# A change to a kernel

A Trainium2 kernel in raw Bass. Each change is traced through the code before it is run; then its result is given, and at the end why.

## The inputs

The reference program's inputs, by name, type and shape:

~~~text
L0_attn_x: float32 [8, 512, 128]
L0_attn_gamma: float32 [128]
L0_attn_beta: float32 [128]
L0_attn_w_ih: float32 [768, 128]
L0_attn_w_hh: float32 [768, 256]
L0_attn_b_ih: float32 [768]
L0_attn_b_hh: float32 [768]
L0_attn_w_out: float32 [128, 256]
L0_attn_b_out: float32 [128]
L0_ffn_gate_W: float32 [8, 128]
L0_ffn_gate_b: float32 [8]
L0_ffn_wi_W: float32 [512, 128]
L0_ffn_wi_b: float32 [512]
L0_ffn_wo_W: float32 [128, 512]
L0_ffn_wo_b: float32 [128]
L0_ffn_lora_A: float32 [8, 4, 128]
L0_ffn_lora_B: float32 [8, 512, 4]
L1_attn_W_in: float32 [1040, 128]
L1_attn_b_in: float32 [1040]
L1_attn_in_ln_w: float32 [128]
L1_attn_in_ln_b: float32 [128]
L1_attn_W_out: float32 [128, 256]
L1_attn_out_ln_w: float32 [128]
L1_attn_out_ln_b: float32 [128]
L1_attn_smear_factor: float32 [16]
L1_attn_log_scale: float32 [16]
L1_ffn_w_gate: int32 [384, 128]
L1_ffn_w_up: int32 [384, 128]
L1_ffn_w_down: int32 [128, 384]
~~~

## The kernel

This version passes the check below. Parts that the changes do not touch are left out, as marked.

~~~python
from contextlib import ExitStack
import concourse.bass as bass
from concourse import mybir
F32 = mybir.dt.float32
BF16 = mybir.dt.bfloat16
FP16 = mybir.dt.float16
I32 = mybir.dt.int32
U32 = mybir.dt.uint32
ALU = mybir.AluOpType
ACT = mybir.ActivationFunctionType
AX = mybir.AxisListType
P = 128
B, S, D = 8, 512, 128
NT = S // P
H = 256
HC = H // P
F, E, R = 512, 8, 4
FC = F // P
HEADS, DH = 16, 16
DE = HEADS * DH
# ... lines 21 to 23 left out
NEG_BIG = -1e10
U = 4
NSTEP = HC * B
GS = P // B
NG = S // GS
class Signal:
    def __init__(self, sem, per=1, credit=0):
        self.sem, self.per, self.credit = sem, per, credit
    def value(self, eng, b, k=None):
        v = b * self.per + (self.credit + (self.per if k is None else k))
        return v if isinstance(v, int) else eng.snap(v)
    def before(self, eng, b):
        return self.value(eng, b, 0)
def build(nc, x_d, gamma_d, beta_d, w_ih_d, w_hh_d, b_ih_d, b_hh_d, w_out_d, b_out_d,
# ... lines 38 to 40 left out
    top = ExitStack()
    with top:
        def sb(ctx, name, shape, dt=F32):
            return ctx.enter_context(nc.sbuf_tensor(name, shape, dt))
        X = sb(top, "X", [P, NT * B, D])
        by_sequence = X[:, :, :].rearrange("p (t b) d -> p t b d", b=B)
        MV = sb(top, "MV", [P, B * NT, 2])
        RR = sb(top, "RR", [P, B * NT])
        half = sb(top, "half", [P, B * NT])
        eps = sb(top, "eps", [P, NT])
        ident = sb(top, "ident", [P, P])
        identb = sb(top, "identb", [P, P], BF16)
        identh = sb(top, "identh", [P, P], FP16)
        winT = sb(top, "winT", [P, 4 * DE + HEADS])
# ... lines 55 to 64 left out
        bqk = sb(top, "bqk", [P, 4])
        ilw = sb(top, "ilw", [P, 1])
        ilb = sb(top, "ilb", [P, 1])
# ... lines 68 to 70 left out
        bvpy = sb(top, "bvpy", [P, 2 * DE + HEADS])
        olw = sb(top, "olw", [P, D])
        olb = sb(top, "olb", [P, D])
        iota_e = sb(top, "iota_e", [P, E, R])
        hs8 = sb(top, "hs8", [8, 6])
        qsc = sb(top, "qsc", [P, 6])
# ... lines 77 to 86 stand in the diff
        def x_moments(dve, s_t, m, st, mv, kept):
            with dve.Fori(0, NT) as k:
                for b in range(B):
                    dve.bn_stats(s_t[:, b, :], X[:, bass.ds(dve.snap(k * B + b), 1), :].rearrange("p o d -> p (o d)")).then_inc(st.sem, 1)
# ... lines 91 to 95 left out
        def by_sequences(first, last):
            return lambda x: x.rearrange("p (t b) -> p t b", b=B)[:, :, first:last]
        def token_scales(pool, tmp, step, view, done=0):
            var, tmp, rr, power = view(MV[:, :, 1]), view(tmp[:, :]), view(RR[:, :]), view(half[:, :])
            pool.tensor_scalar(tmp, var, 1.0 + EPS, EPS * EPS, ALU.mult, ALU.add).then_inc(step, 1)
            pool.wait_ge(step, done + 1)
            pool.tensor_tensor(rr, tmp, power, ALU.pow).then_inc(step, 1)
# ... lines 103 to 115 left out
        XM = sb(gru_scope, "XM", [P, NG + 2, D])
# ... lines 117 to 142 left out
        loads_x = signal("loads_x", 16)
        loads_f = signal("loads_second_layer")
        loads_late = signal("loads_late")
# ... lines 146 to 149 left out
        ctx = ExitStack()
        with ctx:
# ... lines 152 to 215 left out
            def _(pool):
# ... lines 217 to 226 left out
                pool.affine_select(out=ident[:, :], in_=ident[:, :], compare_op=ALU.not_equal, fill=1.0, base=0,
                                   pattern=[[-1, P]], channel_multiplier=1).then_inc(consts.sem, 1)
                pool.affine_select(out=sel8[:, :], in_=sel8[:, :], compare_op=ALU.is_ge, fill=0.0, base=0,
                                   pattern=[[1, P]], channel_multiplier=-DH).then_inc(consts.sem, 1)
                pool.wait_ge(consts.sem, 10)
                pool.tensor_copy(identb[:, :], ident[:, :]).then_inc(consts.sem, 1)
                pool.affine_select(out=sel8[:, :], in_=sel8[:, :], compare_op=ALU.is_ge, fill=0.0, base=DH - 1,
                                   pattern=[[-1, P]], channel_multiplier=DH).then_inc(consts.sem, 1)
                pool.memset(brow[:, :], 0.0).then_inc(consts.sem, 1)
# ... lines 236 to 241 stand in the diff
                pe.wait_ge(loads_hh.sem, 16)
                for bank, chunks in enumerate(([(c, 0) for c in range(4)], [(c, 1) for c in range(4)],
                                               [(4, 0), (5, 0), (4, 1), (5, 1)])):
                    for i, (c, kc) in enumerate(chunks):
# ... lines 246 to 300 left out
            def _(dve):
# ... lines 302 to 355 left out
                dve.tensor_tensor(BP[:, :, 2], BR[:, :], BP[:, :, 1], ALU.subtract).then_inc(bias_v.sem, 1)
                dve.wait_ge(high_w.sem, 1)
                dve.scalar_tensor_tensor(flat(W2), flat(whhT), S_gru, flat(W1), ALU.mult, ALU.subtract).then_inc(low_w.sem, 1)
                dve.wait_ge(high_w.sem, 2)
# ... lines 360 to 366 stand in the diff
        ctx = ExitStack()
        with ctx:
# ... lines 369 to 373 left out
            HR = sb(ctx, "HR", [P, 2, NSTEP])
# ... lines 375 to 384 left out
            pZ = PS[:, 2:4, :]
            pN = PS[:, 4:6, :]
# ... lines 387 to 394 stand in the diff
            y_hi = Signal(y_high.sem, 1, 1)
# ... lines 396 to 402 stand in the diff
            hexp = Signal(kept_a.sem, 1, 2)
            hv = Signal(reduced.sem, 1, 4)
            hv_ps = Signal(high_w.sem, 1, 2)
            wsc = Signal(sc_v.sem, 1, 8)
# ... lines 407 to 495 left out
                def value(v):
                    return v if isinstance(v, int) else eng.snap(v)
# ... lines 498 to 544 left out
            def _(sp):
# ... lines 546 to 564 left out
                sp.dma_start(hs8[:, 0:2], smear_d.rearrange("(c h) -> h c", c=2),
                             allow_slow_non_contiguous=True).then_inc(loads_late.sem, 16)
                sp.dma_start(hs8[:, 2:4], log_scale_d.rearrange("(c h) -> h c", c=2),
                             allow_slow_non_contiguous=True).then_inc(loads_late.sem, 16)
                sp.wait_ge(loads_x.sem, loads_x.before(sp, GS))
# ... lines 570 to 584 stand in the diff
                    _, m, r_t, r_s = sets[i]
                    pool.wait_ge(mv[i].sem, mv[i].value(pool, u))
                    pool.tensor_tensor(r_t[:, :], m[:, 1:2], eps[:, 0:1], ALU.add).then_inc(rs[i].sem, 1)
# ... lines 588 to 622 left out
                def product(gate, p, k, state, mc, kc, W, part):
                    bank, g = gates[gate]
                    w = (HC * g + mc) * P
                    at = (mc * U + k) * B
                    return pe.matmul(bank[:, p, at:at + B], W[:, kc, w:w + P], state[:, part, kc, :],
                                     start=False, stop=True, skip_group_check=True)
# ... lines 629 to 1127 left out
        KM, KF = 99, 102
        NG4 = HEADS // 4
        STACK_DMAS = 13
        SINGLES, PAIRS, ALL4 = ((0,), (1,), (2,), (3,)), ((0, 1), (2, 3)), ((0, 1, 2, 3),)
        ITEMS = (SINGLES, SINGLES, PAIRS, ALL4)
        FIRST = (0, 4, 8, 10, 11)
        NI = FIRST[-1]
        SLOTS = NI * NG4
        ctx = ExitStack()
        with ctx:
# ... lines 1138 to 1140 left out
            QS = sb(ctx, "QS", [P, 2, HEADS, S], BF16)
            KS = sb(ctx, "KS", [P, 2, HEADS, S], BF16)
            VV = sb(ctx, "VV", [P, 2, NT, HEADS, 32])
            SP = sb(ctx, "SP", [P, 2, NT, DE])
            PT = sb(ctx, "PT", [P, 2, 4, S])
            XN = sb(ctx, "XN", [P, NT, D])
            XT = sb(ctx, "XT", [P, 2, S])
            QF = sb(ctx, "QF", [P, 2, S])
            KF_ = sb(ctx, "KF_", [P, 2, S])
            KK = sb(ctx, "KK", [P, 2, S])
            PQ = sb(ctx, "PQ", [P, 2, 3, S], BF16)
            PK = sb(ctx, "PK", [P, 2, 3, S], BF16)
            RES = sb(ctx, "RES", [P, S])
            YB = sb(ctx, "YB", [P, NT, HEADS])
            SG = sb(ctx, "SG", [P, NT, HEADS])
            PR = sb(ctx, "PR", [P, NT, HEADS])
# ... lines 1157 to 1163 stand in the diff
            QA = sb(ctx, "QA", [P, NT, 4, 32], BF16)
            OT = sb(ctx, "OT", [P, S])
# ... lines 1166 to 1171 left out
            rta = sb(ctx, "rta", [P, B * NT])
            sets = []
# ... lines 1174 to 1183 stand in the diff
            p_x = PS[:, 0:2, :]
            p_e = PS[:, 2:4, :]
            p_o = PS[:, 4, :]
            p_m = PS[:, 5, :]
            p_a = PS[:, 6, :]
            p_b = PS[:, 7, :]
# ... lines 1190 to 1196 stand in the diff
            aaggr = signal("att_x_aggr", NT)
            arst = signal("att_rstd_steps", 2)
            xn = signal("xn_ready", NT)
            xnT_ps = signal("xnT_ps")
            xnT = signal("xnT_ready")
            y_ps = signal("y_ps")
            yb = signal("yb_ready")
            th = signal("gate_tanh_ready")
            sg = signal("gate_sigmoid_ready")
            qk_ps = signal("qk_ps", 4)
# ... lines 1207 to 1213 stand in the diff
            sp_ = signal("silu_ready", NT)
            pos_ps = signal("pos_ps")
            ka = signal("ka_ready", 5)
            kaT_ps = signal("kaT_ps")
            kaT = signal("kaT_ready")
            q_out = signal("q_parts_to_dram", 16 * 2)
            k_out = signal("k_parts_to_dram", 16 * 2)
# ... lines 1221 to 1277 left out
            dt = signal("downT_kept")
            out_ps = signal("down_ps")
# ... lines 1280 to 1303 stand in the diff
                            (None if before is None else (before, 1 - p, g + NG4)) if g < 0 else
                            (None if after is None else (after, 1 - p, g - NG4)))
# ... lines 1306 to 1333 left out
            def _(sp):
                def project(b, p):
                    at = slice(b, b + 1) if isinstance(b, int) else bass.ds(b, 1)
                    one = lambda ap: ap.rearrange("o a n -> (o a) n") if len(ap.shape) == 3 else ap.rearrange("o s a n -> (o s) a n")
# ... lines 1338 to 1344 stand in the diff
                    sp.dma_start(one(ad[at]), KAT[:, :]).then_inc(a_out.sem, 16)
                    if not (isinstance(b, int) and b < 2):
                        sp.wait_ge(e_ps.sem, sp.snap(b * (NI * NG4) - NI * NG4))
                    sp.wait_ge(q_out.sem, q_out.value(sp, b))
# ... lines 1349 to 1355 stand in the diff
                    sp.dma_start(KS[96:KF, p, :, :], one(ad[at]).rearrange("(h r) n -> r h n", r=6)).then_inc(stack_in[p].sem, 16)
# ... lines 1357 to 1366 stand in the diff
                        project(sp.snap(q * 2 + p), p)
                for b in range(B):
                    sp.wait_ge(x4.sem, b + 1)
                    sp.dma_start(out_d[b].rearrange("(t p) d -> p t d", p=P), by_sequence[:, :, b, :]).then_inc(stored.sem, 16)
                sp.wait_ge(stored.sem, 16 * B)
# ... lines 1372 to 1398 stand in the diff
                    pool.wait_ge(arst.sem, arst.value(pool, b))
# ... lines 1400 to 1422 stand in the diff
                    if i == 24 and b + 1 < B:
                        scales(b + 1)
                def nothing(*_):
                    pass
                def scale(b, i):
# ... lines 1428 to 1462 left out
                def f_add(b):
                    x = by_sequence[:, :, b, :]
                    pool.wait_ge(f_n1.sem, NT * (b + 1))
                    pool.tensor_tensor(x, x, FN[:, b % 2, :, :], ALU.add).then_inc(x4.sem, 1)
# ... lines 1467 to 1473 stand in the diff
                        output(*last, 10)
                    if i == 2:
                        output(*last, 32)
# ... lines 1477 to 1489 left out
            def _(pe):
                def project_qk(b, p, i):
                    first = isinstance(b, int) and b == 0
                    if i == 3:
                        if not first:
                            pe.wait_ge(sp_.sem, 3 if isinstance(b, int) and b == 1 else sp_.value(pe, b, -5))
                        pe.wait_ge(xn.sem, xn.value(pe, b))
                        for t in range(NT):
                            last = pe.transpose(p_b[:, t * P:(t + 1) * P], XN[:, t, :], ident[:, :])
                        last.then_inc(xnT_ps.sem, 1)
                    if i == 6:
                        if not first:
                            pe.wait_ge(sp_.sem, 4 if isinstance(b, int) and b == 1 else sp_.value(pe, b, -4))
                        pe.wait_ge(xnT.sem, xnT.value(pe, b))
                        p_y = p_a[:, 0:NT * HEADS].rearrange("p (t h) -> p t h", t=NT)
                        for t in range(NT):
                            last = pe.matmul(p_y[:, t, :], XT[:, p, t * P:(t + 1) * P], winT[:, 4 * DE:], start=True, stop=True)
                        last.then_inc(y_ps.sem, 1)
                    for c in {6: (0,), 8: (1,), 9: (2,), 10: (3,)}.get(i, ()):
                        if c == 1:
                            pe.wait_ge(yb.sem, yb.value(pe, b))
                        if c >= 2:
                            pe.wait_ge(qk.sem, qk.value(pe, b, c - 1))
                        pe.matmul(PS[:, 7 - c % 2, :], winT[:, c * P:(c + 1) * P], XT[:, p, :],
# ... lines 1514 to 1521 stand in the diff
                        for k in range(t + 1):
                            last = pe.matmul(p_p[:, t, :], (tri if k == t else ones)[:, :], SG[:, k, :],
                                             start=(k == 0), stop=(k == t))
                        if t == NT - 1:
                            last.then_inc(pos_ps.sem, 1)
                    if i == 21:
                        pe.wait_ge(qk.sem, qk.value(pe, b))
                        pe.wait_ge(ka.sem, ka.value(pe, b))
                        p_k = p_a.bitcast(BF16)[0:HEADS * 6, 0:S]
# ... lines 1531 to 1536 stand in the diff
                            if b == 0:
                                pe.wait_ge(bv.sem, 8)
                            if before is None:
# ... lines 1540 to 1581 left out
                def rows_of_maxima(b, p, g, k, in_use):
                    if k == 7:
# ... lines 1584 to 1586 left out
                        for t in range(NT):
# ... lines 1588 to 1596 stand in the diff
                    max_item(b, p, g, it, n)
# ... lines 1598 to 1680 left out
                def turn_out(b):
# ... lines 1682 to 1686 left out
                    for t in range(NT):
                        last = pe.transpose(p_out(b)[:, t * P:(t + 1) * P], DT[:, t * P:(t + 1) * P], ident[:, :])
                    last.then_inc(out_ps.sem, 1)
                def beside_last(i):
# ... lines 1691 to 1697 stand in the diff
                    if i < B:
# ... lines 1699 to 1720 left out
            def _(act):
                act.activation(warm[:, :], half[:, 0:1], ACT.Tanh).then_inc(warmed.sem, 1)
                act.wait_ge(acon2.sem, 1)
                def project_qk(b, p, i):
                    first = isinstance(b, int) and b == 0
                    if i == 4:
                        act.wait_ge(xnT_ps.sem, xnT_ps.value(act, b))
# ... lines 1728 to 1734 stand in the diff
                                           bias=bqs[:, c:c + 1]).then_inc(qk.sem, 1)
                        else:
                            act.activation(KF_[:, c - 2, :], PS[:, 9 - c, :], ACT.Identity, bias=bqk[:, c:c + 1]).then_inc(qk.sem, 1)
                    if i == 8:
                        act.wait_ge(yb.sem, yb.value(act, b))
                        act.activation(SG[:, :, :], YB[:, :, :], ACT.Tanh, scale=0.5).then_inc(th.sem, 1)
                    if i == 22:
                        act.wait_ge(kaT_ps.sem, kaT_ps.value(act, b))
# ... lines 1743 to 1748 stand in the diff
                        act.activation(TH[:, t % 2, :], PS[:, 7 - t % 2, DE:], ACT.Tanh, scale=0.5).then_inc(pth.sem, 1)
                def rows_of_maxima(b, p, g, k, in_use):
# ... lines 1751 to 1754 left out
                def nothing(*_):
# ... lines 1756 to 1808 left out
                def beside_last(i):
                    for b in {18: (0,), 20: (1,)}.get(i, ()):
# ... lines 1811 to 1817 stand in the diff
                        gate(i, 0)
                    if i == 0:
                        values_late(*last, NG4 - 1, 1)
# ... lines 1821 to 1836 left out
                        gate(i, 2)
            @block.vector
            def _(dve):
                dve.tensor_tensor(bqs[:, :], bqk[:, 0:2], qsc[:, 4:6], ALU.mult).then_inc(acon2.sem, 1)
                def moments(b, t):
                    dve.bn_stats(STa[:, t, :], X[:, t * B + b, :]).then_inc(astats.sem, 1)
                def moments_out(b):
# ... lines 1844 to 1867 stand in the diff
                            dve.wait_ge(arst.sem, arst.value(dve, b))
                            if not (isinstance(b, int) and b == 0):
                                dve.wait_ge(xnT_ps.sem, xnT_ps.before(dve, b))
                        for t in pair:
                            if isinstance(b, int):
                                at = slice(t * B + b, t * B + b + 1)
# ... lines 1874 to 1885 left out
                    for c in {11: (0,), 13: (1,)}.get(i, ()):
                        dve.wait_ge(qk.sem, qk.value(dve, b, 3 + c))
                        dve.tensor_scalar(KK[:, c, :], KF_[:, c, :], qsc[:, c:c + 1], None, ALU.mult).then_inc(kk1.sem, 1)
                    for c in {12: (0,), 14: (1,)}.get(i, ()):
                        dve.wait_ge(kk1.sem, kk1.value(dve, b, c + 1))
# ... lines 1891 to 1902 stand in the diff
                        moments_out(b + 1)
                    if i == 17:
                        dve.wait_ge(pos_ps.sem, pos_ps.value(dve, b))
                        dve.tensor_copy(KA[:, :, :, 0], p_p).then_inc(ka.sem, 1)
                    if i == 18:
                        dve.wait_ge(ka.sem, ka.value(dve, b, 1))
                        dve.tensor_tensor(PR[:, :, :], p_p, KA[:, :, :, 0], ALU.subtract).then_inc(ka.sem, 1)
                    if i == 19:
                        dve.wait_ge(ka.sem, ka.value(dve, b, 2))
# ... lines 1912 to 1917 stand in the diff
                            dve.wait_ge(gated.sem, gated.value(dve, before))
                        dve.wait_ge(vp_ps.sem, vp_ps.value(dve, b, t + 1))
                        dve.tensor_copy(VV[:, p, t, :, 0:DH], PS[:, 7 - t % 2, 0:DE].rearrange("p (h d) -> p h d", d=DH)).then_inc(vv.sem, 1)
# ... lines 1921 to 1930 left out
                def maxima(b, p, g, it, n):
                    reduce_item(b, g, it, n)
# ... lines 1933 to 2032 left out
                def beside_last(i):
                    for b in {12: (0,), 14: (1,), 33: (2,)}.get(i, ()):
# ... lines 2035 to 2041 stand in the diff
                        hidden(i, 0)
# ... lines 2043 to 2087 left out
~~~

## The check

Each version is built for the chip and then run in the instruction-level simulator with its race detector on. The run must end, and the outputs must be finite and agree with the reference within bounds. A version can fail by a data race, a semaphore race, a deadlock, NaN or inf, wrong values, a read of memory that it has not written, or a refusal by the build. The simulator fills memory that was never written with NaN and refuses most reads of bytes that still belong to an earlier tile.

## Change 1, to the kernel above

~~~diff
--- before.py
+++ after.py
@@ -77,10 +77,16 @@
         kscale = sb(top, "kscale", [P, 4])
         S_gru = kscale[:, 2:3]
         PS = top.enter_context(nc.psum_tensor("PS", [P, 8, 512], F32))
+        tri = sb(top, "tri", [P, P])
+        ones = sb(top, "ones_a", [P, P])
+        maskU = sb(top, "maskU", [P, P], BF16)
+        maskL = sb(top, "maskL", [P, P], BF16)
+        onesw = sb(top, "ones_w", [P, P], BF16)
         def signal(name, per=1, credit=0):
             return Signal(top.enter_context(nc.semaphore(name)), per, credit)
         passed = signal("passed").sem
         warmed = signal("tanh_table_loaded")
+        acon = signal("att_consts")
         def hold(eng, sem, value):
             eng.wait_ge(sem, value)
             eng.sem_inc(passed, 1)
@@ -236,6 +242,18 @@
                 pool.tensor_copy(identh[:, :], ident[:, :]).then_inc(consts.sem, 1)
                 pool.wait_ge(aggr.sem, 2)
                 row_scales(pool, MG[:, 0:2, 0:2], rt[:, :, :], MG[:, 0:2, 2:4], rstd, lambda k: k)
+                pool.memset(tri[:, :], 1.0).then_inc(acon.sem, 1)
+                pool.memset(ones[:, :], 1.0).then_inc(acon.sem, 1)
+                pool.memset(maskU[:, :], 0.0).then_inc(acon.sem, 1)
+                pool.memset(maskL[:, :], 0.0).then_inc(acon.sem, 1)
+                pool.memset(onesw[:, :], 1.0).then_inc(acon.sem, 1)
+                pool.wait_ge(acon.sem, 5)
+                pool.affine_select(out=tri[:, :], in_=tri[:, :], compare_op=ALU.is_ge, fill=0.0, base=0,
+                                   pattern=[[1, P]], channel_multiplier=-1).then_inc(acon.sem, 1)
+                pool.affine_select(out=maskU[:, :], in_=maskU[:, :], compare_op=ALU.is_ge, fill=NEG_BIG, base=0,
+                                   pattern=[[-1, P]], channel_multiplier=1).then_inc(acon.sem, 1)
+                pool.affine_select(out=maskL[:, :], in_=maskL[:, :], compare_op=ALU.is_ge, fill=NEG_BIG, base=0,
+                                   pattern=[[1, P]], channel_multiplier=-1).then_inc(acon.sem, 1)
             @block.tensor
             def _(pe):
                 pe.wait_ge(consts.sem, 12)
@@ -360,7 +378,6 @@
                 dve.scalar_tensor_tensor(V2[:, :], wihT[:, :], S_gru, V1[:, :], ALU.mult, ALU.subtract).then_inc(low_w.sem, 1)
                 dve.wait_ge(y_high.sem, 1)
                 dve.tensor_tensor(Y2[:, 0:P], PS[:, 0, 0:P], Y1[:, 0:P], ALU.subtract).then_inc(y_low.sem, 1)
-        xs_d = nc.dram_tensor("x_steps", (S, B, D), F32).ap()
         SLOTS = GS
         RG = 3
         LAG = 2
@@ -387,8 +404,7 @@
             hr_start = signal("hr_start")
             x_stats = Signal(stats.sem, 1, 2)
             x_aggr = Signal(aggr.sem, 1, 2)
-            x_back0 = Signal(loads_x.sem, 16, 32 * GS)
-            x_back = Signal(loads_late.sem, 16, 16 * N_LATE)
+            x_back = Signal(loads_x.sem, 16, 32 * GS)
             x_rstd = Signal(rstd.sem, 3, 3)
             yn = Signal(y_ready.sem, 1, 2)
             y_ps = Signal(yT_ps.sem, 1, 1)
@@ -396,7 +412,6 @@
             y_lo = Signal(y_low.sem, 1, 1)
             x_kept = signal("x_moments_kept")
             x_done = signal("x_rows_ready")
-            x_out = signal("x_rows_to_dram", 16)
             batch_ps = Signal(turned.sem, 1, 5)
             batch_in = Signal(kept.sem, 1, 2)
             casts = Signal(bias_v.sem, 1, 11)
@@ -570,15 +585,13 @@
                 for t in range(GS):
                     load_x(sp, t, X_NEXT, NG, loads_x)
                 sp.wait_ge(loads_late.sem, 16 * N_LATE)
+                sp.wait_ge(loads_x.sem, loads_x.before(sp, 2 * GS))
                 for u in range(NG):
                     sp.wait_ge(x_done.sem, u + 1)
-                    sp.dma_start(xs_d[u * GS:(u + 1) * GS].rearrange("t b d -> (t b) d"), XM[:, u, :]).then_inc(x_out.sem, 16)
-                    k = u // (NG // NT)
-                    if u % (NG // NT) == NG // NT - 1:
-                        sp.wait_ge(x_out.sem, 16 * (u + 1))
-                        for first, n, back in ((0, 1, x_back0), (1, B - 1, x_back)):
-                            sp.dma_start(X[:, k * B + first:k * B + first + n, :],
-                                         xs_d[k * P:(k + 1) * P, first:first + n, :]).then_inc(back.sem, 16)
+                    k, first = u // (NG // NT), (u % (NG // NT)) * GS
+                    sp.dma_start(X[first:first + GS, k * B:(k + 1) * B, :].rearrange("p n d -> p (n d)"),
+                                 XM[:, u, :]).then_inc(x_back.sem, 16)
+                sp.wait_ge(x_back.sem, x_back.value(sp, NG - 1))
             @block.gpsimd
             def _(pool):
                 def scale(u, i):
@@ -1157,7 +1170,6 @@
             KA = sb(ctx, "KA", [P, NT, HEADS, 6], BF16)
             KAT = sb(ctx, "KAT", [HEADS * 6, S], BF16)
             bv3 = sb(ctx, "bv3", [P, 2 * DE], BF16)
-            onesw = sb(ctx, "ones_w", [P, P], BF16)
             TH = sb(ctx, "TH", [P, 2, DE])
             MX = sb(ctx, "MX", [P, 2, 4, NT])
             MR = sb(ctx, "MR", [P, 4, NT])
@@ -1174,10 +1186,6 @@
             for i in range(2):
                 sets.append((sb(ctx, f"sta{i}", [P, NT, 6]), sb(ctx, f"mva{i}", [P, NT, 2]),
                              sb(ctx, f"rt_a{i}", [P, NT]), sb(ctx, f"rs_a{i}", [P, NT])))
-            tri = sb(ctx, "tri", [P, P])
-            ones = sb(ctx, "ones_a", [P, P])
-            maskU = sb(ctx, "maskU", [P, P], BF16)
-            maskL = sb(ctx, "maskL", [P, P], BF16)
             bqs = sb(ctx, "bqs", [P, 2])
             warm = sb(ctx, "warm4", [P, 1])
             onesb = sb(ctx, "onesb", [KM - 96, S], BF16)
@@ -1190,7 +1198,6 @@
             bvr = PT[:, 0, 0:2, :]
             bvp = PT[:, 1, 0:2, :].rearrange("p a n -> p (a n)").bitcast(BF16)[:, 0:6 * DE].rearrange("p (k n) -> p k n", k=3)
             bv = signal("v_bias_parts")
-            acon = signal("att_consts")
             ones_set = signal("ones_row_set")
             acon2 = signal("q_bias_ready")
             astats = signal("att_x_stats", NT)
@@ -1207,7 +1214,9 @@
             qk = signal("qk_ready", 4)
             kk1 = signal("k_scaled", 2)
             kk2 = signal("k_smeared", 2)
-            parts = signal("parts_ready", 16)
+            parts_q = signal("q_parts_ready", 8)
+            parts_k = signal("k_parts_ready", 8)
+            first_in = [signal("first_stacks_in", 16 * 14), Signal(x_done.sem, 16 * 12, NG)]
             vp_ps = signal("vp_ps", NT)
             vv = signal("values_ready", NT)
             pth = signal("silu_tanh_ready", NT)
@@ -1280,24 +1289,25 @@
             f_n1 = signal("e_n1_ready", NT)
             x4 = signal("x4_ready")
             stored = signal("stored", 16)
+            def turn(b, c):
+                return (0, 2, 1, 3)[c] if isinstance(b, int) and b == 0 else c
             block = ctx.enter_context(nc.Block())
-            def sequences(eng, item, max_parts, values_late, heads_out, rows_of_maxima, output, project_v, project_qk, maxima, beside_last):
+            def sequences(eng, item, max_parts, values_late, heads_out, rows_of_maxima, output, project_v, project_qk, maxima, first_sequence, beside_last):
                 def start():
-                    for i in range(SLOTS):
-                        project_qk(0, 0, i)
+                    first_sequence()
                     for i in range(SLOTS):
                         project_v(0, 0, i, None)
-                    for i in range(SLOTS):
-                        project_qk(1, 1, i)
                     for j in range(NT):
                         for n in range(len(ITEMS[j])):
                             maxima(0, 0, 0, j, n)
                     for k in range(NI):
                         max_parts(0, 0, 0, k)
                         rows_of_maxima(0, 0, 0, k, None)
-                    for j in range(NT):
-                        for n in range(len(ITEMS[j])):
-                            maxima(0, 0, 1, j, n)
+                    items = [(j, n) for j in range(NT) for n in range(len(ITEMS[j]))]
+                    for i in range(SLOTS):
+                        project_qk(1, 1, i)
+                        if i % 4 == 3:
+                            maxima(0, 0, 1, *items[i // 4])
                 def body(b, p, before, after, after2):
                     def group(g):
                         return (b, p, g) if 0 <= g < NG4 else (
@@ -1338,7 +1348,7 @@
                     def head_rows(dram, s):
                         return one(dram[at])[s, :, :].rearrange("(h d) n -> d h n", d=DH)
                     for c in range(2):
-                        sp.wait_ge(parts.sem, parts.value(sp, b, 4 * (c + 1)))
+                        sp.wait_ge(parts_q.sem, parts_q.value(sp, b, 4 * (c + 1)))
                         sp.dma_start(one(qd[at])[:, c * P:(c + 1) * P, :].rearrange("s p n -> p s n"),
                                      PQ[:, c, :, :]).then_inc(q_out.sem, 16)
                     sp.wait_ge(kaT.sem, kaT.value(sp, b))
@@ -1349,7 +1359,7 @@
                     for r, part in enumerate((0, 0, 0, 1, 1, 2)):
                         sp.dma_start(QS[r * DH:(r + 1) * DH, p, :, :], head_rows(qd, part)).then_inc(stack_in[p].sem, 16)
                     for c in range(2):
-                        sp.wait_ge(parts.sem, parts.value(sp, b, 8 + 4 * (c + 1)))
+                        sp.wait_ge(parts_k.sem, parts_k.value(sp, b, 4 * (c + 1)))
                         sp.dma_start(one(kd[at])[:, c * P:(c + 1) * P, :].rearrange("s p n -> p s n"),
                                      PK[:, c, :, :]).then_inc(k_out.sem, 16)
                     sp.wait_ge(a_out.sem, a_out.value(sp, b))
@@ -1357,10 +1367,38 @@
                     sp.wait_ge(k_out.sem, k_out.value(sp, b))
                     for r, part in enumerate((0, 1, 2, 0, 1, 0)):
                         sp.dma_start(KS[r * DH:(r + 1) * DH, p, :, :], head_rows(kd, part)).then_inc(stack_in[p].sem, 16)
+                def project_first():
+                    def out(c, parts, done, dram, src):
+                        sp.wait_ge(parts.sem, parts.value(sp, 0, 4 * (c + 1)))
+                        sp.dma_start(dram[0][:, c * P:(c + 1) * P, :].rearrange("s p n -> p s n"), src[:, c, :, :]).then_inc(done.sem, 16)
+                    def back(dst, dram, order, heads, done):
+                        for r, part in enumerate(order):
+                            sp.dma_start(dst[r * DH:(r + 1) * DH, 0, heads, :],
+                                         dram[0][part].rearrange("(h d) n -> d h n", d=DH)[:, heads, :]).then_inc(done.sem, 16)
+                    q_order, k_order = (0, 0, 0, 1, 1, 2), (0, 1, 2, 0, 1, 0)
+                    h0, h1, h23 = slice(0, 4), slice(4, 8), slice(8, HEADS)
+                    out(0, parts_q, q_out, qd, PQ)
+                    out(0, parts_k, k_out, kd, PK)
+                    sp.wait_ge(q_out.sem, 16)
+                    back(QS, qd, q_order, h0, first_in[0])
+                    sp.wait_ge(k_out.sem, 16)
+                    back(KS, kd, k_order, h0, first_in[0])
+                    out(1, parts_q, q_out, qd, PQ)
+                    sp.wait_ge(kaT.sem, kaT.value(sp, 0))
+                    sp.dma_start(ad[0], KAT[:, :]).then_inc(a_out.sem, 16)
+                    back(QS, qd, q_order, h1, first_in[1])
+                    sp.wait_ge(a_out.sem, a_out.value(sp, 0))
+                    sp.dma_start(KS[96:KF, 0, :, :], ad[0].rearrange("(h r) n -> r h n", r=6)).then_inc(first_in[0].sem, 16)
+                    back(KS, kd, k_order, h1, first_in[1])
+                    out(1, parts_k, k_out, kd, PK)
+                    sp.wait_ge(q_out.sem, 32)
+                    back(QS, qd, q_order, h23, stack_in[0])
+                    sp.wait_ge(k_out.sem, 32)
+                    back(KS, kd, k_order, h23, stack_in[0])
                 sp.wait_ge(ones_set.sem, 1)
-                for p in range(2):
-                    sp.dma_start(QS[96:KM, p, :, :], onesb[:, :].unsqueeze(1).to_broadcast([KM - 96, HEADS, S])).then_inc(stack_in[p].sem, 16)
-                project(0, 0)
+                for p, done in ((0, first_in[0]), (1, stack_in[1])):
+                    sp.dma_start(QS[96:KM, p, :, :], onesb[:, :].unsqueeze(1).to_broadcast([KM - 96, HEADS, S])).then_inc(done.sem, 16)
+                project_first()
                 project(1, 1)
                 with sp.Fori(1, B // 2) as q:
                     for p in range(2):
@@ -1372,27 +1410,6 @@
             @block.gpsimd
             def _(pool):
                 pool.memset(onesb[:, :], 1.0).then_inc(ones_set.sem, 1)
-                pool.memset(tri[:, :], 1.0).then_inc(acon.sem, 1)
-                pool.memset(ones[:, :], 1.0).then_inc(acon.sem, 1)
-                pool.memset(maskU[:, :], 0.0).then_inc(acon.sem, 1)
-                pool.memset(maskL[:, :], 0.0).then_inc(acon.sem, 1)
-                pool.memset(onesw[:, :], 1.0).then_inc(acon.sem, 1)
-                pool.wait_ge(acon.sem, 5)
-                pool.wait_ge(aaggr.sem, aaggr.value(pool, 0))
-                token_scales(pool, rta, arst.sem, by_sequences(0, 1), 0)
-                pool.wait_ge(arst.sem, arst.value(pool, 0))
-                pool.memset(VV[:, :, :, :, DH:32], 0.0).then_inc(acon.sem, 1)
-                pool.memset(KA[:, :, :, :], 1.0).then_inc(acon.sem, 1)
-                pool.memset(QA[:, :, :, :], 1.0).then_inc(acon.sem, 1)
-                pool.wait_ge(acon.sem, 8)
-                pool.memset(VV[:, :, :, :, DH:DH + 1], 1.0).then_inc(acon.sem, 1)
-                pool.affine_select(out=tri[:, :], in_=tri[:, :], compare_op=ALU.is_ge, fill=0.0, base=0,
-                                   pattern=[[1, P]], channel_multiplier=-1).then_inc(acon.sem, 1)
-                pool.affine_select(out=maskU[:, :], in_=maskU[:, :], compare_op=ALU.is_ge, fill=NEG_BIG, base=0,
-                                   pattern=[[-1, P]], channel_multiplier=1).then_inc(acon.sem, 1)
-                pool.affine_select(out=maskL[:, :], in_=maskL[:, :], compare_op=ALU.is_ge, fill=NEG_BIG, base=0,
-                                   pattern=[[1, P]], channel_multiplier=-1).then_inc(acon.sem, 1)
-                pool.wait_ge(acon.sem, 12)
                 def scales(b):
                     pool.wait_ge(aaggr.sem, aaggr.value(pool, b))
                     token_scales(pool, rta, arst.sem, by_sequences(b, b + 1), 2 * b)
@@ -1400,23 +1417,31 @@
                 def split(b, i):
                     c = i % 2
                     if i < 2:
-                        src, dst = QF, PQ
-                        hold(pool, qk.sem, qk.value(pool, b, i + 1))
+                        src, dst, parts = QF, PQ, parts_q
+                        hold(pool, qk.sem, qk.value(pool, b, 1 + turn(b, i)))
                         if not (isinstance(b, int) and b == 0):
                             hold(pool, q_out.sem, q_out.before(pool, b))
                     else:
-                        src, dst = KK, PK
+                        src, dst, parts = KK, PK, parts_k
                         hold(pool, kk2.sem, kk2.value(pool, b, c + 1))
                         if not (isinstance(b, int) and b == 0):
                             hold(pool, k_out.sem, k_out.before(pool, b))
                     pool.tensor_copy(dst[:, c, 0, :], src[:, c, :]).then_inc(parts.sem, 1)
-                    pool.wait_ge(parts.sem, parts.value(pool, b, 4 * i + 1))
+                    pool.wait_ge(parts.sem, parts.value(pool, b, 4 * c + 1))
                     pool.tensor_tensor(RES[:, :], src[:, c, :], dst[:, c, 0, :], ALU.subtract).then_inc(parts.sem, 1)
-                    hold(pool, parts.sem, parts.value(pool, b, 4 * i + 2))
+                    hold(pool, parts.sem, parts.value(pool, b, 4 * c + 2))
                     pool.tensor_copy(dst[:, c, 1, :], RES[:, :]).then_inc(parts.sem, 1)
-                    pool.wait_ge(parts.sem, parts.value(pool, b, 4 * i + 3))
+                    pool.wait_ge(parts.sem, parts.value(pool, b, 4 * c + 3))
                     pool.tensor_tensor(dst[:, c, 2, :], RES[:, :], dst[:, c, 1, :], ALU.subtract).then_inc(parts.sem, 1)
-                    hold(pool, parts.sem, parts.value(pool, b, 4 * i + 4))
+                    hold(pool, parts.sem, parts.value(pool, b, 4 * c + 4))
+                def first_sequence():
+                    scales(0)
+                    split(0, 0)
+                    pool.memset(VV[:, :, :, :, DH:32], 0.0).then_inc(acon.sem, 1)
+                    pool.wait_ge(acon.sem, 9)
+                    pool.memset(VV[:, :, :, :, DH:DH + 1], 1.0).then_inc(acon.sem, 1)
+                    split(0, 1)
+                    scales(1)
                 def project_qk(b, p, i):
                     for c in {8: (0,), 10: (1,), 14: (2,), 16: (3,)}.get(i, ()):
                         split(b, c)
@@ -1467,7 +1492,7 @@
                 def beside_last(i):
                     for b in {13: (0,), 15: (1,), 35: (2,)}.get(i, ()):
                         f_scale(b, 0)
-                sequences(pool, nothing, nothing, nothing, nothing, nothing, output, nothing, project_qk, nothing, beside_last)
+                sequences(pool, nothing, nothing, nothing, nothing, nothing, output, nothing, project_qk, nothing, first_sequence, beside_last)
                 last = (B - 1, 1)
                 for i in range(B + 2):
                     if i == 0:
@@ -1514,8 +1539,6 @@
                                   start=True, stop=True).then_inc(qk_ps.sem, 1)
                     for t in {12: (0, 1), 13: (2,), 14: (3,)}.get(i, ()):
                         if t == 0:
-                            if first:
-                                pe.wait_ge(acon.sem, 12)
                             pe.wait_ge(qk.sem, qk.value(pe, b, 3))
                             pe.wait_ge(sg.sem, sg.value(pe, b))
                         p_p = p_b[:, 0:NT * HEADS].rearrange("p (t h) -> p t h", t=NT)
@@ -1531,6 +1554,33 @@
                         for t in range(NT):
                             last = pe.transpose(p_k[:, t * P:(t + 1) * P], KA[:, t, :, :].rearrange("p h r -> p (h r)"), identb[:, :])
                         last.then_inc(kaT_ps.sem, 1)
+                def first_sequence():
+                    pe.wait_ge(xn.sem, xn.value(pe, 0))
+                    for t in range(NT):
+                        last = pe.transpose(p_b[:, t * P:(t + 1) * P], XN[:, t, :], ident[:, :])
+                    last.then_inc(xnT_ps.sem, 1)
+                    pe.wait_ge(xnT.sem, xnT.value(pe, 0))
+                    def product(c, bank):
+                        pe.matmul(PS[:, bank, :], winT[:, c * P:(c + 1) * P], XT[:, 0, :], start=True, stop=True).then_inc(qk_ps.sem, 1)
+                    product(0, 7)
+                    product(2, 0)
+                    for t in range(NT):
+                        last = pe.matmul(p_a[:, t * HEADS:(t + 1) * HEADS], XT[:, 0, t * P:(t + 1) * P], winT[:, 4 * DE:], start=True, stop=True)
+                    last.then_inc(y_ps.sem, 1)
+                    product(1, 1)
+                    product(3, 2)
+                    pe.wait_ge(acon.sem, 8)
+                    pe.wait_ge(sg.sem, sg.value(pe, 0))
+                    for t in range(NT):
+                        for k in range(t + 1):
+                            last = pe.matmul(PS[:, 3, t * HEADS:(t + 1) * HEADS], (tri if k == t else ones)[:, :], SG[:, k, :],
+                                             start=(k == 0), stop=(k == t))
+                    last.then_inc(pos_ps.sem, 1)
+                    pe.wait_ge(ka.sem, ka.value(pe, 0))
+                    p_k = p_a.bitcast(BF16)[0:HEADS * 6, 0:S]
+                    for t in range(NT):
+                        last = pe.transpose(p_k[:, t * P:(t + 1) * P], KA[:, t, :, :].rearrange("p h r -> p (h r)"), identb[:, :])
+                    last.then_inc(kaT_ps.sem, 1)
                 def project_v(b, p, i, before):
                     for t in {29: (0,), 31: (1,), 33: (2,), 35: (3,)}.get(i, ()):
                         if t == 0:
@@ -1588,9 +1638,11 @@
                             last = pe.transpose(p_m.bitcast(BF16)[:, t * P:(t + 1) * P], QA[:, t, :, :].rearrange("p i r -> p (i r)"), identb[:, :])
                         last.then_inc(m_ps.sem, 1)
                 def stacks(b, p, g):
-                    if g == 0:
-                        loaded = b * (STACK_DMAS * 8) + (STACK_DMAS * 16 - STACK_DMAS * 8 * p + 16)
-                        pe.wait_ge(stack_in[p].sem, loaded if isinstance(b, int) else pe.snap(loaded))
+                    if b == 0 and g < 2:
+                        pe.wait_ge(first_in[g].sem, first_in[g].value(pe, 0))
+                    if g == (2 if b == 0 else 0):
+                        loaded = STACK_DMAS * 16 * (b // 2 + 1)
+                        pe.wait_ge(stack_in[p].sem, loaded + 16 if p else loaded - 16)
                 def maxima(b, p, g, it, n):
                     if it == 0 and n == 0:
                         stacks(b, p, g)
@@ -1691,7 +1743,7 @@
                     if i == 28:
                         pe.wait_ge(mx_.sem, mx_.value(pe, B - 1))
                         turn_in(0)
-                sequences(pe, item, nothing, values_late, heads_out, rows_of_maxima, output, project_v, project_qk, maxima, beside_last)
+                sequences(pe, item, nothing, values_late, heads_out, rows_of_maxima, output, project_v, project_qk, maxima, first_sequence, beside_last)
                 last = (B - 1, 1)
                 pe.wait_ge(ex.sem, ex.value(pe, B - 1, NI * NG4 - 1))
                 for i in range(B + 1):
@@ -1728,7 +1780,8 @@
                         act.activation(XT[:, p, :], p_b, ACT.Identity, scale=ilw[:, 0:1], bias=ilb[:, 0:1]).then_inc(xnT.sem, 1)
                     for c in {7: (0,), 9: (1,), 10: (2,), 11: (3,)}.get(i, ()):
                         if c == 0 and not first:
-                            act.wait_ge(parts.sem, parts.before(act, b))
+                            act.wait_ge(parts_q.sem, parts_q.before(act, b))
+                            act.wait_ge(parts_k.sem, parts_k.before(act, b))
                         act.wait_ge(qk_ps.sem, qk_ps.value(act, b, c + 1))
                         if c < 2:
                             act.activation(QF[:, c, :], PS[:, 7 - c, :], ACT.Identity, scale=qsc[:, 4 + c:5 + c],
@@ -1743,6 +1796,23 @@
                         if not first:
                             act.wait_ge(a_out.sem, a_out.before(act, b))
                         act.activation(KAT[:, :], p_a.bitcast(BF16)[0:HEADS * 6, 0:S], ACT.Copy).then_inc(kaT.sem, 1)
+                def first_sequence():
+                    act.wait_ge(xnT_ps.sem, xnT_ps.value(act, 0))
+                    act.activation(XT[:, 0, :], p_b, ACT.Identity, scale=ilw[:, 0:1], bias=ilb[:, 0:1]).then_inc(xnT.sem, 1)
+                    def queries(c, bank):
+                        act.wait_ge(qk_ps.sem, qk_ps.value(act, 0, 1 + turn(0, c)))
+                        act.activation(QF[:, c, :], PS[:, bank, :], ACT.Identity, scale=qsc[:, 4 + c:5 + c], bias=bqs[:, c:c + 1]).then_inc(qk.sem, 1)
+                    def keys(c, bank):
+                        act.wait_ge(qk_ps.sem, qk_ps.value(act, 0, 1 + turn(0, 2 + c)))
+                        act.activation(KF_[:, c, :], PS[:, bank, :], ACT.Identity, bias=bqk[:, 2 + c:3 + c]).then_inc(qk.sem, 1)
+                    queries(0, 7)
+                    keys(0, 0)
+                    act.wait_ge(yb.sem, yb.value(act, 0))
+                    act.activation(SG[:, :, :], YB[:, :, :], ACT.Tanh, scale=0.5).then_inc(th.sem, 1)
+                    queries(1, 1)
+                    keys(1, 2)
+                    act.wait_ge(kaT_ps.sem, kaT_ps.value(act, 0))
+                    act.activation(KAT[:, :], p_a.bitcast(BF16)[0:HEADS * 6, 0:S], ACT.Copy).then_inc(kaT.sem, 1)
                 def project_v(b, p, i, before):
                     for t in {30: (0,), 32: (1,), 34: (2,), 36: (3,)}.get(i, ()):
                         act.wait_ge(vv.sem, vv.value(act, b, t + 1))
@@ -1811,7 +1881,7 @@
                         normal_in(b)
                     if i == 29:
                         high(0)
-                sequences(act, item, nothing, values_late, nothing, rows_of_maxima, output, project_v, project_qk, nothing, beside_last)
+                sequences(act, item, nothing, values_late, nothing, rows_of_maxima, output, project_v, project_qk, nothing, first_sequence, beside_last)
                 last = (B - 1, 1)
                 for i in range(B + 2):
                     if i < B:
@@ -1844,24 +1914,30 @@
                     dve.wait_ge(astats.sem, astats.value(dve, b))
                     for t in range(NT):
                         dve.bn_aggr(MV[:, t * B + b, :], STa[:, t, :]).then_inc(aaggr.sem, 1)
-                def value_bias():
-                    dve.tensor_copy(bvp[:, 0, :], bvpy[:, 0:2 * DE]).then_inc(bv.sem, 1)
-                    dve.wait_ge(bv.sem, 1)
-                    dve.tensor_tensor(bvr[:, 0, :], bvpy[:, 0:2 * DE], bvp[:, 0, :], ALU.subtract).then_inc(bv.sem, 1)
-                    dve.wait_ge(bv.sem, 2)
-                    dve.tensor_copy(bvp[:, 1, :], bvr[:, 0, :]).then_inc(bv.sem, 1)
-                    dve.wait_ge(bv.sem, 3)
-                    dve.tensor_tensor(bvp[:, 2, :], bvr[:, 0, :], bvp[:, 1, :], ALU.subtract).then_inc(bv.sem, 1)
-                    dve.wait_ge(bv.sem, 4)
-                    dve.tensor_scalar(bvr[:, 0, :], bvp[:, 0, :], ident[:, 0:1], None, ALU.mult).then_inc(bv.sem, 1)
-                    dve.wait_ge(bv.sem, 5)
-                    dve.scalar_tensor_tensor(bvr[:, 1, :], bvp[:, 1, :], ident[:, 1:2], bvr[:, 0, :], ALU.mult, ALU.add).then_inc(bv.sem, 1)
-                    dve.wait_ge(bv.sem, 6)
-                    dve.scalar_tensor_tensor(bv3[:, :], bvp[:, 2, :], ident[:, 2:3], bvr[:, 1, :], ALU.mult, ALU.add).then_inc(bv.sem, 2)
-                dve.wait_ge(x_back0.sem, x_back0.value(dve, NT - 1))
+                def value_bias(steps):
+                    for n in steps:
+                        if n:
+                            dve.wait_ge(bv.sem, n)
+                        if n == 0:
+                            dve.tensor_copy(bvp[:, 0, :], bvpy[:, 0:2 * DE]).then_inc(bv.sem, 1)
+                        if n == 1:
+                            dve.tensor_tensor(bvr[:, 0, :], bvpy[:, 0:2 * DE], bvp[:, 0, :], ALU.subtract).then_inc(bv.sem, 1)
+                        if n == 2:
+                            dve.tensor_copy(bvp[:, 1, :], bvr[:, 0, :]).then_inc(bv.sem, 1)
+                        if n == 3:
+                            dve.tensor_tensor(bvp[:, 2, :], bvr[:, 0, :], bvp[:, 1, :], ALU.subtract).then_inc(bv.sem, 1)
+                        if n == 4:
+                            dve.tensor_scalar(bvr[:, 0, :], bvp[:, 0, :], ident[:, 0:1], None, ALU.mult).then_inc(bv.sem, 1)
+                        if n == 5:
+                            dve.scalar_tensor_tensor(bvr[:, 1, :], bvp[:, 1, :], ident[:, 1:2], bvr[:, 0, :], ALU.mult, ALU.add).then_inc(bv.sem, 1)
+                        if n == 6:
+                            dve.scalar_tensor_tensor(bv3[:, :], bvp[:, 2, :], ident[:, 2:3], bvr[:, 1, :], ALU.mult, ALU.add).then_inc(bv.sem, 2)
                 for t in range(NT):
                     moments(0, t)
                 moments_out(0)
+                dve.memset(KA[:, :, :, :], 1.0).then_inc(acon2.sem, 1)
+                dve.memset(QA[:, :, :, :], 1.0).then_inc(acon2.sem, 1)
+                value_bias((0, 1, 2))
                 def project_qk(b, p, i):
                     for pair in {0: (0, 1), 1: (2, 3)}.get(i, ()) and ({0: (0, 1), 1: (2, 3)}[i],):
                         if i == 0:
@@ -1891,12 +1967,8 @@
                         dve.scalar_tensor_tensor(KK[:, c, 1:S], KF_[:, c, 0:S - 1], qsc[:, 2 + c:3 + c], KK[:, c, 1:S],
                                                  ALU.mult, ALU.add).then_inc(kk2.sem, 1)
                     p_p = p_b[:, 0:NT * HEADS].rearrange("p (t h) -> p t h", t=NT)
-                    if b == 0 and i == 15:
-                        value_bias()
                     if 20 <= i < 20 + NT and b + 1 < B:
                         if i == 20:
-                            if b == 0:
-                                dve.wait_ge(x_back.sem, x_back.value(dve, NT - 1))
                             dve.wait_ge(aaggr.sem, aaggr.value(dve, b))
                         moments(b + 1, i - 20)
                     if i == 24 and b + 1 < B:
@@ -1912,6 +1984,51 @@
                         dve.tensor_copy(KA[:, :, :, 1], PR[:, :, :]).then_inc(ka.sem, 1)
                         dve.wait_ge(ka.sem, ka.value(dve, b, 3))
                         dve.tensor_tensor(KA[:, :, :, 2], PR[:, :, :], KA[:, :, :, 1], ALU.subtract).then_inc(ka.sem, 2)
+                def first_sequence():
+                    dve.wait_ge(arst.sem, arst.value(dve, 0))
+                    for t in range(NT):
+                        at = t * B
+                        dve.tensor_scalar(XN[:, t, :], X[:, at, :], MV[:, at, 0:1], RR[:, at:at + 1],
+                                          ALU.subtract, ALU.mult).then_inc(xn.sem, 1)
+                    value_bias((3, 4, 5, 6))
+                    def smear(c):
+                        dve.wait_ge(qk.sem, qk.value(dve, 0, 1 + turn(0, 2 + c)))
+                        dve.tensor_scalar(KK[:, c, :], KF_[:, c, :], qsc[:, c:c + 1], None, ALU.mult).then_inc(kk1.sem, 1)
+                        dve.wait_ge(kk1.sem, c + 1)
+                        dve.scalar_tensor_tensor(KK[:, c, 1:S], KF_[:, c, 0:S - 1], qsc[:, 2 + c:3 + c], KK[:, c, 1:S],
+                                                 ALU.mult, ALU.add).then_inc(kk2.sem, 1)
+                    def split(c):
+                        rest = PT[:, 0, 3, :]
+                        dve.wait_ge(kk2.sem, c + 1)
+                        dve.tensor_copy(PK[:, c, 0, :], KK[:, c, :]).then_inc(parts_k.sem, 1)
+                        dve.wait_ge(parts_k.sem, 4 * c + 1)
+                        dve.tensor_tensor(rest, KK[:, c, :], PK[:, c, 0, :], ALU.subtract).then_inc(parts_k.sem, 1)
+                        dve.wait_ge(parts_k.sem, 4 * c + 2)
+                        dve.tensor_copy(PK[:, c, 1, :], rest).then_inc(parts_k.sem, 1)
+                        dve.wait_ge(parts_k.sem, 4 * c + 3)
+                        dve.tensor_tensor(PK[:, c, 2, :], rest, PK[:, c, 1, :], ALU.subtract).then_inc(parts_k.sem, 1)
+                    smear(0)
+                    dve.wait_ge(y_ps.sem, y_ps.value(dve, 0))
+                    dve.tensor_tensor(YB[:, :, :], p_a[:, 0:NT * HEADS].rearrange("p (t h) -> p t h", t=NT),
+                                      bvpy[:, 2 * DE:].unsqueeze(1).to_broadcast([P, NT, HEADS]), ALU.add).then_inc(yb.sem, 1)
+                    split(0)
+                    dve.wait_ge(th.sem, th.value(dve, 0))
+                    dve.tensor_scalar(SG[:, :, :], SG[:, :, :], 0.5, 0.5, ALU.mult, ALU.add).then_inc(sg.sem, 1)
+                    smear(1)
+                    p_p = PS[:, 3, 0:NT * HEADS].rearrange("p (t h) -> p t h", t=NT)
+                    dve.wait_ge(acon2.sem, 3)
+                    dve.wait_ge(pos_ps.sem, pos_ps.value(dve, 0))
+                    dve.tensor_copy(KA[:, :, :, 0], p_p).then_inc(ka.sem, 1)
+                    dve.wait_ge(ka.sem, 1)
+                    dve.tensor_tensor(PR[:, :, :], p_p, KA[:, :, :, 0], ALU.subtract).then_inc(ka.sem, 1)
+                    dve.wait_ge(ka.sem, 2)
+                    dve.tensor_copy(KA[:, :, :, 1], PR[:, :, :]).then_inc(ka.sem, 1)
+                    dve.wait_ge(ka.sem, 3)
+                    dve.tensor_tensor(KA[:, :, :, 2], PR[:, :, :], KA[:, :, :, 1], ALU.subtract).then_inc(ka.sem, 2)
+                    split(1)
+                    for t in range(NT):
+                        moments(1, t)
+                    moments_out(1)
                 def project_v(b, p, i, before):
                     for t in {30: (0,), 32: (1,), 34: (2,), 36: (3,)}.get(i, ()):
                         if t == 0 and before is not None:
@@ -2035,7 +2152,7 @@
                         moments_in(b)
                     if i == 31:
                         f_low(0)
-                sequences(dve, item, max_parts, nothing, heads_out, nothing, output, project_v, project_qk, maxima, beside_last)
+                sequences(dve, item, max_parts, nothing, heads_out, nothing, output, project_v, project_qk, maxima, first_sequence, beside_last)
                 last = (B - 1, 1)
                 for i in range(B + 1):
                     if i < B:
~~~

### Trace

1. Hunks in order.
- `tri`, `ones`, `maskU`, `maskL`, `onesw` and semaphore `acon` move to `top`. Their memsets and selects move to the first block's pool.
- Write-back of x: `xs_d` and `x_out` go. Each u copies `XM[:, u, :]` straight into X, counted on `loads_x`. SP waits for all of it.
- `parts` becomes `parts_q` and `parts_k`. `first_in` is added, its second entry on `x_done.sem`.
- `turn` and `first_sequence` are added, and `start()` interleaves `project_qk(1,1,i)` with `maxima(0,0,1)`.
- SP gains `project_first`. Pool, PE, ACT and DVE each gain a `first_sequence`. `stacks` gets new counts. `value_bias` is cut into steps. The memsets of KA and QA move to DVE.

2. Write-back data. u=0 gives k=0, first=0, u=7 gives k=0, first=112, u=8 gives k=1, first=0, and u=31 gives k=3, first=112. The source partition order is (t b), 128 rows of 128. The destination is 16 partitions of 1024 in order p, n, d. Both hold 16384 elements, and t*8+b flattens the same way. The destination keeps its partition in dim 0, as the DMA rules need. The two sides differ in shape ([16,1024] against [128,128]), and the printed lines do not settle how the builder treats that.

3. Write-back count. The credit is 32*16=512, and SP first waits `loads_x.before(sp, 2 * GS)` = 512. The last wait is 31*16+512+16 = 1024 = 512+32*16, the full count. The removed DVE waits `x_back0` and `x_back` guarded reads of X in the next block. SP now waits within the GRU block, so those reads come after it. X is now written from u=0 rather than after u=7. Whether another reader of X remains in that block stands in lines left out.

4. Constants. Five memsets and three selects give `acon`=8. PE's `pe.wait_ge(acon.sem, 8)` matches. Pool's VV memset makes 9, it waits 9, and the ones column makes 10. Does anybody wait for 10? No printed wait does. PE reads VV only in the heads, after `stacks(0,0,1)` in `start()`. That waits `first_in[1]`, whose DMAs SP issues after `out(1, parts_q, ...)` has seen parts_q 8. Those increments come from pool's `split(0, 1)`, issued after the memset. A Pool core finishes its share of one instruction before starting the next, and completion needs all eight cores, so the memset has landed. DVE's values go to columns 0:DH, apart from DH:32.

5. Order of products. PE issues c = 0, 2, 1, 3 in banks 7, 0, 1, 2. `turn` gives 0, 2, 1, 3 for c = 0..3. ACT waits qk_ps 1 for queries(0), 2 for keys(0), 3 for queries(1) and 4 for keys(1). These are the same products. Its qk increments fall in that order. Pool waits qk 1 and 3, and `smear` waits 2 and 4. All agree.

6. PSUM banks. Bank 7 is overwritten by product(0) after `xnT`, so ACT has read the transposes. Bank 6 takes y, then the KA transposes after ka=5 (1+1+1+2). DVE's YB read precedes those on its FIFO. DVE reads the sums in bank 3 before ka reaches 5. Could `maxima(0,0,0)` overwrite banks 0 and 1 while ACT reads? `stacks` waits `first_in[0]`, which includes DMAs issued after SP saw kaT. ACT is strict FIFO and the KAT copy is its last operation. That orders banks 0, 1 and 2. Waits before the value products are partly left out, but `bv` ends at 6+2=8 as PE expects.

7. Cycles.
- DVE: arst(0), XN, `value_bias`, smear(0) on qk 2, YB on y_ps, split(0), th, smear(1) on qk 4, pos_ps, ka, split(1), moments(1).
- ACT issues keys(0) before waiting for yb, and DVE emits yb before waiting for th.
- PE issues products 1 and 3 before waiting for sg.
- Pool's `scales(1)` waits aaggr 8, which DVE reaches without any later pool result.
- SP's first waits are parts_q 4, then parts_k 4.

No cycle appears.

8. Stack counts. `first_in[0]`: 6 QS + 6 KS + 1 KA + 1 ones = 14. `first_in[1]`: 12 DMAs from credit 32, threshold 224. `stack_in[0]` for b=0: 12 DMAs = 192 = 208-16. For b=2: 192+208=400=416-16. For b=1: 208+16. Could b=2's DMAs satisfy the wait for 192? SP waits e_ps 44 first, which PE reaches afterwards. The snap is gone, yet b is used as a Python int in PE, as in `b + 1 < B` elsewhere, so this holds.

9. Does `first_in[1]` on `x_done` break something? The Trainium skill's DMA page advises dedicating a semaphore that is 0 at first DMA use. Here compute has raised it to NG=32. All increments and waits of the GRU block lie earlier, and PE's 224 needs all 12 full completions, so no shortfall is found. Builder treatment remains a risk.

10. DRAM bounce. q_out 16 is waited while only chunk 0 is in flight, and k_out likewise. Heads 0 to 7 lie in rows 0 to 127, which is chunk 0, so h0 and h1 are covered. Heads 8 to 15 wait 32 on both. `a_out` is waited before KS rows 96 on.

11. Same-engine hazards on DVE.
- STa is rewritten by moments(1) without the old aaggr wait. However, DVE passed arst(0), which pool raises only after aaggr(0).
- `rest` in PT[:,0,3] is clear of bvr (PT[:,0,0:2]). split(1) rewrites it after parts_k 5, which is past split(0)'s last read.
- KA's memset is closed by `dve.wait_ge(acon2.sem, 3)` (bqs 1, KA 2, QA 3).

12. Sequence 1. ACT waits parts_q 8 and parts_k 8 before overwriting QF and then KF_. KK follows through qk. Pool's parts_k wait for 9 comes after kk2 3, which follows ACT's wait for 8, so DVE's eight increments are ordered before pool's. PK waits k_out 32. Pool's RES is guarded by the final hold.

13. Interleave. 44 slots, a maxima at each i%4==3, items 0..10: eleven items of 4+4+2+1. All engines follow one order. project_qk(1) uses banks 6 and 7 beside maxima. The banks of maxima are only partly visible, but in the body the two already run side by side. All four calls pass `first_sequence` in the right position.

14. Forecast. No fault follows from the printed lines. The riskiest new access is PE overwriting banks 0 to 3, closed by `pe.wait_ge(first_in[g].sem, first_in[g].value(pe, 0))`. Remaining doubts are the unequal DMA shapes, the reused `x_done` and earlier readers of X. The version is expected to pass.

Verdict before the run: it passes the check (chance of passing: 71 in 100).

### Result

The version passed the check. It also gave the right result on a Trainium2 chip.

## Why change 1 passed

A near version failed with a data race:

~~~text
RaceCondition: Single-core race (core 0)
WRITE(QS) without proper synchronization with prior op READ(XM) that updates loads_x to 528, but this WRITE only waited on loads_x >= 512. Both are SDMA packets (numbered per (queue, engine) ring, over the whole run, in the order their producers registered them): prior is packets on HWDGE queue of SP (qSPDynamicHW) engines 0,1,2,3,4,5,6,7,8,9,10,11,12,13,14,15 (#69 on engine 0); current is packets on HWDGE queue of SP (qSPDynamicHW) engines 0,1,2 (#101 on engine 0): the two DMAs spray these bytes over their engines differently (or the simulator does not know which engine moves which byte of on [cut]
[cut]
~~~

From that version to this one:

~~~diff
--- before.py
+++ after.py
@@ -592,4 +592,5 @@
                     sp.dma_start(X[first:first + GS, k * B:(k + 1) * B, :].rearrange("p n d -> p (n d)"),
                                  XM[:, u, :]).then_inc(x_back.sem, 16)
+                sp.wait_ge(x_back.sem, x_back.value(sp, NG - 1))
             @block.gpsimd
             def _(pool):
@@ -1908,6 +1909,4 @@
             def _(dve):
                 dve.tensor_tensor(bqs[:, :], bqk[:, 0:2], qsc[:, 4:6], ALU.mult).then_inc(acon2.sem, 1)
-                dve.memset(KA[:, :, :, :], 1.0).then_inc(acon2.sem, 1)
-                dve.memset(QA[:, :, :, :], 1.0).then_inc(acon2.sem, 1)
                 def moments(b, t):
                     dve.bn_stats(STa[:, t, :], X[:, t * B + b, :]).then_inc(astats.sem, 1)
@@ -1934,10 +1933,10 @@
                         if n == 6:
                             dve.scalar_tensor_tensor(bv3[:, :], bvp[:, 2, :], ident[:, 2:3], bvr[:, 1, :], ALU.mult, ALU.add).then_inc(bv.sem, 2)
-                value_bias((0, 1, 2, 3))
-                dve.wait_ge(x_back.sem, x_back.value(dve, NG - 1))
                 for t in range(NT):
                     moments(0, t)
                 moments_out(0)
-                value_bias((4, 5, 6))
+                dve.memset(KA[:, :, :, :], 1.0).then_inc(acon2.sem, 1)
+                dve.memset(QA[:, :, :, :], 1.0).then_inc(acon2.sem, 1)
+                value_bias((0, 1, 2))
                 def project_qk(b, p, i):
                     for pair in {0: (0, 1), 1: (2, 3)}.get(i, ()) and ({0: (0, 1), 1: (2, 3)}[i],):
@@ -1992,4 +1991,5 @@
                         dve.tensor_scalar(XN[:, t, :], X[:, at, :], MV[:, at, 0:1], RR[:, at:at + 1],
                                           ALU.subtract, ALU.mult).then_inc(xn.sem, 1)
+                    value_bias((3, 4, 5, 6))
                     def smear(c):
                         dve.wait_ge(qk.sem, qk.value(dve, 0, 1 + turn(0, 2 + c)))
~~~

The easiest place to break was the memory under `XM`. The write-back DMAs now read it on SP's queue, and later SP DMAs write `QS`, which the message shows on the same bytes.

In the near version SP issued the 32 copies after waiting only for 512, then went on. The message pairs WRITE(QS) with the READ(XM) that takes `loads_x` to 528 = 512 + 16, the u = 0 copy. The write is likely the ones-row DMA into `QS[96:KM, p, :, :]`: KM - 96 = 3 partitions give k = 3, matching engines 0,1,2. The near version's only wait for the full count was DVE's `dve.wait_ge(x_back.sem, x_back.value(dve, NG - 1))`. SP never executes that, and `ones_set` does not carry it.

Here `sp.wait_ge(x_back.sem, x_back.value(sp, NG - 1))` holds SP until 512 + 32*16 = 1024, so every read of `XM` has ended. It also covers DVE's reads of `X` once the block is left. Before the change, `sp.wait_ge(x_out.sem, 16 * (u + 1))` protected `XM`.

The rule is on the DMA skill page: within one ring a later write comes after an earlier read, but nothing orders two DMAs across the engines over which their packets are spread, and only the full completion count shows that a DMA has ended. The message applies it.

The trace in hindsight. The forecast was right. Step 3 decided it: its count of 1024 is the line that matters, but it used the line only for `X`. No step asked which later tile takes the bytes of `XM`, and step 14 named PE's banks 0 to 3 as the riskiest access.

Step 7 is false in "SP's first waits are parts_q 4": `sp.wait_ge(ones_set.sem, 1)` stands before it. Pool raises that first, so no cycle follows.

The result settles the doubts of steps 2 and 9: the build accepts the [16,1024] against [128,128] copy, and reusing `x_done` works. The simulator found no race with earlier readers of `X`, step 3's open point. Steps 3, 6 and 13 rested partly on left-out lines.

To carry over. When DMAs that read a scoped buffer lose their completion wait or move to a new semaphore, check that the engine issuing the next scope's DMAs waits for their full count, itself or through a signal or block exit that comes after another engine's wait; a wait on another engine that nothing carries to it does not order them, and the shared queue orders a later write after an earlier read only within one ring.
